# Re-laid token rows (identity and residual columns swapped) and narrower end-of-expert padding writes, issued from one queue

A Trainium2 kernel in raw Bass, reviewed for correctness before it was run.

## The reference

~~~python
import numpy as np
import jax
import jax.numpy as jnp
def _softmax(x, axis=-1):
    return jax.nn.softmax(x, axis=axis)
def _gelu(x):
    return jax.nn.gelu(x, approximate=True)
def _silu(x):
    return jax.nn.silu(x)
def _sigmoid(x):
    return jax.nn.sigmoid(x)
def _layernorm(x, axis=-1, eps=1e-05):
    m = jnp.mean(x, axis=axis, keepdims=True)
    v = jnp.var(x, axis=axis, keepdims=True)
    return (x - m) / jnp.sqrt(v + eps)
def _scatter_add(tgt, idx, src, axis=0):
    return tgt.at[idx].add(src)
def _segment_sum(src, seg, n):
    return jax.ops.segment_sum(src, seg, n)
kernel_name = 'mk_adaln_ffn_d2_seqx_r8_825364'
def setup_inputs(seed: int=0):
    np.random.seed(seed)
    _w = jnp.asarray
    def _rec_inputs():
        import jax
        import jax.numpy as jnp
        _rk = jax.random.key(seed)
        x = -0.000125 + 0.9999 * jax.random.normal(jax.random.fold_in(_rk, 1), (32, 128, 128), jnp.float32)
        _lenS = 128 - jax.random.randint(jax.random.fold_in(_rk, 7), (32,), 0, max(1, 128 // 4) + 1, jnp.int32)
        _lenS2 = 128 - jax.random.randint(jax.random.fold_in(_rk, 8), (32,), 0, max(1, 128 // 4) + 1, jnp.int32)
        condB_deltat = jax.random.uniform(jax.random.fold_in(_rk, 11), (32,), jnp.float32, 0.0, 1.99976)
        itok_B_0_6 = jax.random.randint(jax.random.fold_in(_rk, 12), (32,), 0, 7, jnp.int32)
        return (x, condB_deltat, itok_B_0_6)
    x, condB_deltat, itok_B_0_6 = _rec_inputs()
    def _L0_cond_setup():
        import jax, jax.numpy as jnp
        import numpy as np
        B, F, T = (32, 64, 128)
        key = jax.random.key(seed)
        k1, k2, k3, k4 = jax.random.split(key, 4)
        x = jax.random.normal(k1, (B, 2 * F, T), dtype=jnp.float32)
        delta_t = jax.random.uniform(k2, (B,), dtype=jnp.float32, minval=0.5, maxval=2.0)
        amplitudes = jax.random.uniform(k3, (F,), dtype=jnp.float32, minval=0.7, maxval=1.3)
        frequencies = jax.random.uniform(k4, (F,), dtype=jnp.float32, minval=0.0, maxval=2.0 * np.pi)
        return {'x': x, 'delta_t': delta_t, 'amplitudes': amplitudes, 'frequencies': frequencies}
    _L0_cond_all = _L0_cond_setup()
    _L0_cond_in = {k: v for k, v in _L0_cond_all.items() if k in ('amplitudes', 'frequencies')}
    del _L0_cond_all
    def _L0_ffn_setup():
        import jax, jax.numpy as jnp
        import numpy as np
        D_MODEL = 128
        key = jax.random.key(seed)
        k_x, k_w, k_a1, k_a2 = jax.random.split(key, 4)
        x = jax.random.normal(k_x, (4, 256, D_MODEL), dtype=jnp.float32)
        weight = jax.random.normal(k_w, (D_MODEL, D_MODEL), dtype=jnp.float32) * 0.02
        aux_weight1 = jax.random.normal(k_a1, (D_MODEL, D_MODEL), dtype=jnp.float32) * 0.02
        aux_weight2 = jax.random.normal(k_a2, (D_MODEL, D_MODEL), dtype=jnp.float32) * 0.02
        bias = jnp.zeros((D_MODEL,), dtype=jnp.float32)
        return {'x': x, 'weight': weight, 'aux_weight1': aux_weight1, 'aux_weight2': aux_weight2, 'bias': bias}
    _L0_ffn_all = _L0_ffn_setup()
    _L0_ffn_in = {k: v for k, v in _L0_ffn_all.items() if k in ('weight', 'aux_weight1', 'aux_weight2', 'bias')}
    del _L0_ffn_all
    def _L1_cond_setup():
        import jax, jax.numpy as jnp
        import numpy as np
        N_PROFILES = 8
        HIDDEN = 128
        BOTTLENECK = 128
        EPS = 1e-05
        key = jax.random.key(seed)
        ks = jax.random.split(key, 8)
        B, S, H, K, P = (16, 256, HIDDEN, BOTTLENECK, N_PROFILES)
        down_w = jax.random.normal(ks[0], (P, H, K), dtype=jnp.float32) * (1.0 / np.sqrt(H))
        down_b = jax.random.normal(ks[1], (P, K), dtype=jnp.float32) * 0.01
        up_w = jax.random.normal(ks[2], (P, K, H), dtype=jnp.float32) * (1.0 / np.sqrt(K))
        up_b = jax.random.normal(ks[3], (P, H), dtype=jnp.float32) * 0.01
        ln_g = jnp.ones((P, H), dtype=jnp.float32)
        ln_b = jnp.zeros((P, H), dtype=jnp.float32)
        hidden = jax.random.normal(ks[4], (B, S, H), dtype=jnp.float32)
        profile_ids = jax.random.randint(ks[5], (B,), 0, P)
        return {'hidden': hidden, 'profile_ids': profile_ids, 'down_w': down_w, 'down_b': down_b, 'up_w': up_w, 'up_b': up_b, 'ln_g': ln_g, 'ln_b': ln_b}
    _L1_cond_all = _L1_cond_setup()
    _L1_cond_in = {k: v for k, v in _L1_cond_all.items() if k in ('down_w', 'down_b', 'up_w', 'up_b', 'ln_g', 'ln_b')}
    del _L1_cond_all
    def _L1_ffn_setup():
        import jax, jax.numpy as jnp
        import numpy as np
        D_MODEL, D_FF, N_EXP = (128, 512, 8)
        key = jax.random.key(seed)
        ks = jax.random.split(key, 8)
        s = lambda fan_in: 1.0 / np.sqrt(fan_in)
        x = jax.random.normal(ks[0], (4, 256, D_MODEL), dtype=jnp.float32)
        Wr = jax.random.uniform(ks[1], (N_EXP, D_MODEL), jnp.float32, -s(D_MODEL), s(D_MODEL))
        br = jax.random.uniform(ks[2], (N_EXP,), jnp.float32, -s(D_MODEL), s(D_MODEL))
        W1 = jax.random.uniform(ks[3], (N_EXP, D_FF, D_MODEL), jnp.float32, -s(D_MODEL), s(D_MODEL))
        b1 = jax.random.uniform(ks[4], (N_EXP, D_FF), jnp.float32, -s(D_MODEL), s(D_MODEL))
        W2 = jax.random.uniform(ks[5], (N_EXP, D_MODEL, D_FF), jnp.float32, -s(D_FF), s(D_FF))
        b2 = jax.random.uniform(ks[6], (N_EXP, D_MODEL), jnp.float32, -s(D_FF), s(D_FF))
        return {'x': x, 'Wr': Wr, 'br': br, 'W1': W1, 'b1': b1, 'W2': W2, 'b2': b2}
    _L1_ffn_all = _L1_ffn_setup()
    _L1_ffn_in = {k: v for k, v in _L1_ffn_all.items() if k in ('Wr', 'br', 'W1', 'b1', 'W2', 'b2')}
    del _L1_ffn_all
    return {'x': x, 'condB_deltat': condB_deltat, 'itok_B_0_6': itok_B_0_6, 'L0_cond_amplitudes': _L0_cond_in['amplitudes'], 'L0_cond_frequencies': _L0_cond_in['frequencies'], 'L0_ffn_weight': _L0_ffn_in['weight'], 'L0_ffn_aux_weight1': _L0_ffn_in['aux_weight1'], 'L0_ffn_aux_weight2': _L0_ffn_in['aux_weight2'], 'L0_ffn_bias': _L0_ffn_in['bias'], 'L1_cond_down_w': _L1_cond_in['down_w'], 'L1_cond_down_b': _L1_cond_in['down_b'], 'L1_cond_up_w': _L1_cond_in['up_w'], 'L1_cond_up_b': _L1_cond_in['up_b'], 'L1_cond_ln_g': _L1_cond_in['ln_g'], 'L1_cond_ln_b': _L1_cond_in['ln_b'], 'L1_ffn_Wr': _L1_ffn_in['Wr'], 'L1_ffn_br': _L1_ffn_in['br'], 'L1_ffn_W1': _L1_ffn_in['W1'], 'L1_ffn_b1': _L1_ffn_in['b1'], 'L1_ffn_W2': _L1_ffn_in['W2'], 'L1_ffn_b2': _L1_ffn_in['b2']}
def reference(x, condB_deltat, itok_B_0_6, L0_cond_amplitudes, L0_cond_frequencies, L0_ffn_weight, L0_ffn_aux_weight1, L0_ffn_aux_weight2, L0_ffn_bias, L1_cond_down_w, L1_cond_down_b, L1_cond_up_w, L1_cond_up_b, L1_cond_ln_g, L1_cond_ln_b, L1_ffn_Wr, L1_ffn_br, L1_ffn_W1, L1_ffn_b1, L1_ffn_W2, L1_ffn_b2):
    import jax
    import jax.numpy as jnp
    def _L0_cond_ref(x, delta_t, amplitudes, frequencies):
        import jax, jax.numpy as jnp
        import numpy as np
        B, F, T = (32, 64, 128)
        Bn = x.shape[0]
        Fn = amplitudes.shape[0]
        a = amplitudes[None, :] ** delta_t[:, None]
        ang = frequencies[None, :] * delta_t[:, None]
        c = a * jnp.cos(ang)
        s = a * jnp.sin(ang)
        xr = x.reshape(Bn, Fn, 2, -1)
        x0, x1 = (xr[:, :, 0], xr[:, :, 1])
        out0 = c[..., None] * x0 - s[..., None] * x1
        out1 = s[..., None] * x0 + c[..., None] * x1
        return jnp.stack([out0, out1], axis=2).reshape(x.shape)
    def _L0_ffn_ref(x, weight, aux_weight1, aux_weight2, bias):
        import jax, jax.numpy as jnp
        import numpy as np
        D_MODEL = 128
        h = jnp.einsum('btc,cd->btd', x, weight)
        h = jnp.einsum('btc,cd->btd', h, aux_weight1)
        h = jnp.einsum('btc,cd->btd', h, aux_weight2)
        return jnp.tanh(h + bias)
    def _L1_cond_ref(hidden, profile_ids, down_w, down_b, up_w, up_b, ln_g, ln_b):
        import jax, jax.numpy as jnp
        import numpy as np
        N_PROFILES = 8
        HIDDEN = 128
        BOTTLENECK = 128
        EPS = 1e-05
        Wd = down_w[profile_ids]
        bd = down_b[profile_ids][:, None]
        Wu = up_w[profile_ids]
        bu = up_b[profile_ids][:, None]
        g = ln_g[profile_ids][:, None]
        b = ln_b[profile_ids][:, None]
        z = jax.nn.relu(jnp.einsum('bsh,bhk->bsk', hidden, Wd) + bd)
        y = hidden + jnp.einsum('bsk,bkh->bsh', z, Wu) + bu
        mu = jnp.mean(y, axis=-1, keepdims=True)
        var = jnp.mean(jnp.square(y - mu), axis=-1, keepdims=True)
        return (y - mu) * jax.lax.rsqrt(var + EPS) * g + b
    def _L1_ffn_ref(x, Wr, br, W1, b1, W2, b2):
        import jax, jax.numpy as jnp
        import numpy as np
        D_MODEL, D_FF, N_EXP = (128, 512, 8)
        B, S, D = x.shape
        xf = x.reshape(-1, D)
        logits = xf @ Wr.T + br
        expert_idx = jnp.argmax(logits, axis=-1)
        h = jax.nn.relu(jnp.einsum('td,efd->etf', xf, W1) + b1[:, None, :])
        y = jnp.einsum('etf,edf->etd', h, W2) + b2[:, None, :]
        out = y[expert_idx, jnp.arange(xf.shape[0])]
        return out.reshape(B, S, D)
    x = x + _L0_ffn_ref(_L0_cond_ref(x, condB_deltat, L0_cond_amplitudes, L0_cond_frequencies), L0_ffn_weight, L0_ffn_aux_weight1, L0_ffn_aux_weight2, L0_ffn_bias)
    x = x + _L1_ffn_ref(_L1_cond_ref(x, itok_B_0_6, L1_cond_down_w, L1_cond_down_b, L1_cond_up_w, L1_cond_up_b, L1_cond_ln_g, L1_cond_ln_b), L1_ffn_Wr, L1_ffn_br, L1_ffn_W1, L1_ffn_b1, L1_ffn_W2, L1_ffn_b2)
    return x
_drawn_inputs = setup_inputs
def setup_inputs(seed=0):
    import zlib
    import numpy as np
    out = dict(_drawn_inputs(seed))
    spreads = {'L0_ffn_bias': (0.0, 0.1), 'L1_cond_ln_g': (1.0, 0.2), 'L1_cond_ln_b': (0.0, 0.1)}
    factors = {'L0_cond_amplitudes': 4.64, 'L1_ffn_b1': 2.859}
    for name, (base, spread) in spreads.items():
        noise = np.random.default_rng([zlib.crc32(name.encode()), seed]).standard_normal(out[name].shape)
        drawn = base * np.exp(spread * noise) if base else spread * noise
        out[name] = jnp.asarray(drawn.astype(out[name].dtype))
    for name, factor in factors.items():
        out[name] = (out[name] * factor).astype(out[name].dtype)
    return out
~~~

## The kernel before

This version passed the check below.

Parts that the change does not touch are left out, as marked.

~~~python
from contextlib import ExitStack
import concourse.bass as bass
from concourse import mybir
P = 128
BATCHES = 32
TOKENS = BATCHES * P
EXPERTS = 8
PROFILES = 8
FF = 512
CHUNKS = FF // P
BOTH_HALVES = 6
RES = 6
IDS = 12
BEHIND = 6
PADDED_AT = 3
CATCH_UP = (15, 21, 27)
ADDED_EARLY = 4
GB = 4
GROUPS = BATCHES // GB
GN = GB * P
PART = 2 * GB
PITCH = TOKENS + P
DUMMY = EXPERTS * PITCH
TILES = TOKENS // P + EXPERTS - 1
SOONER = 4
SOON = SOONER * GB - EXPERTS + 1
LATER = TILES - SOON
ROW = 260
ID = 2 * P
NO_TOKEN = float(1 << 20)
CW = 260
ROTS = 3
EP = EXPERTS + P
FOLDS = 2 * PROFILES
PER_BANK = 3
FOLD_STEPS = -(-FOLDS // PER_BANK)
PX1 = EXPERTS + P
PID = EXPERTS + 2 * P
PROW = EXPERTS + ROW
EB = FF + CHUNKS
EW = EB + P
EPS = 1e-5
F32 = mybir.dt.float32
I32 = mybir.dt.int32
BF16 = mybir.dt.bfloat16
ALU = mybir.AluOpType
ACT = mybir.ActivationFunctionType
AX = mybir.AxisListType
TWO_PI_A, TWO_PI_B, TWO_PI_C = 6.28125, 0.0019340515136718750, 1.2556659146e-06
PI_DOWN = 3.1415925
SP, PE, DVE = mybir.EngineType.SP, mybir.EngineType.PE, mybir.EngineType.DVE
ROUND = 1.5 * 2.0 ** 23
def adaln_moe(nc, xT, w0, bias0, waves, prof, cond, wr, br, w1, w2, b2, out):
    rows_d = nc.dram_tensor("expert_rows", (DUMMY + P, ROW), F32).ap()
    out_rows = out.rearrange("b s d -> (b s) d")
    with ExitStack() as ctx:
        def sb(name, shape, dt=F32):
            return ctx.enter_context(nc.sbuf_tensor(name, shape, dt))
        def sem(name):
            return ctx.enter_context(nc.semaphore(name))
        w0_s = sb("w0_s", [P, 3, P])
        t1 = sb("t1", [P, P])
        wp = sb("wp", [P, P])
        bias0_s = sb("bias0_s", [P, 1])
        prof_s = sb("prof_s", [1, BATCHES], I32)
        waves_s = sb("waves_s", [P, 2 + BATCHES])
        amp_s, freq_s, delta_s = waves_s[:, 0:1], waves_s[:, 1:2], waves_s[:, 2:]
        cond_s = sb("cond_s", [P, BATCHES, CW])
        gain_s = sb("gain_s", [P, PROFILES, 2])
        br_s = sb("br_s", [P, EXPERTS])
        w1_s = sb("w1_s", [P, EXPERTS, EW])
        w2_s = sb("w2_s", [P, EXPERTS, CHUNKS, P])
        route_ident = sb("route_ident", [P, EP])
# ... lines 74 to 86 left out
        tau128 = sb("tau128", [1, TILES])
        pad = sb("pad", [P, ROW])
        trig = sb("trig", [P, 7, BATCHES])
        ang, turns, red, cosr, sin_t, cos_t, amp_t = (trig[:, i, :] for i in range(7))
# ... lines 91 to 102 left out
        rstd = sb("rstd", [P, 2, GB])
        payload = sb("payload", [P, BATCHES, PROW])
        top = sb("top", [P, GB])
        tied = sb("tied", [P, GB, EXPERTS])
# ... lines 107 to 124 left out
        esum = sb("esum", [1, TILES])
        pad_row = sb("pad_row", [1, EXPERTS], I32)
        tile_e = sb("tile_e", [1, TILES], I32)
        tile_r = sb("tile_r", [1, TILES], I32)
        rows = sb("rows", [P, 3, ROW])
        ids = sb("ids", [P, IDS], I32)
        zero_i = sb("zero_i", [P, 1], I32)
        tileT = sb("tileT", [P, 3, P])
        stage = sb("stage", [P, 3, EW])
        hT = sb("hT", [P, 3, FF])
        resid = sb("resid", [P, 3, P])
        res = sb("res", [P, RES, P])
        bank = [ctx.enter_context(nc.psum_tensor(f"bank{i}", [P, GN], F32)) for i in range(8)]
# ... lines 138 to 155 left out
        d_late = sem("d_late")
        d_pads = sem("d_pads")
        d_dummy = sem("d_dummy")
        d_rows = [sem(f"d_rows{k}") for k in range(3)]
        d_res = [sem(f"d_res{k}") for k in range(RES)]
        s_const = sem("s_const")
        s_t1 = sem("s_t1")
        s_t1c = sem("s_t1c")
# ... lines 164 to 203 left out
        s_counted = sem("s_counted")
        s_padrow = sem("s_padrow")
        s_table = sem("s_table")
        s_tiles = sem("s_tiles")
# ... lines 208 to 219 left out
        PICKS = 4
        N_CONST = 18
        N_ALL = N_CONST + 1
        block = ctx.enter_context(nc.Block(no_gpsimd_drain=True))
        def loaded(engine, table, first, high, n=3):
            at = slice(first, first + n) if isinstance(first, int) else bass.ds(first, n)
            return nc.values_load_multi_w_load_instructions(
                table[0:1, at], engines=(engine,), min_val=0, max_val=high,
# ... lines 228 to 236 left out
        def _(sp):
            sp.dma_start(waves_s[:, :], waves).then_inc(d_trig, 16)
            sp.dma_start(prof_s[:, :], prof.rearrange("(a n) -> a n", a=1)).then_inc(d_prof, 16)
            sp.dma_start(x1T[:, 0, :], xT[:, 0:GN]).then_inc(d_x[0], 16)
            sp.dma_start(x1T[:, 1, :], xT[:, GN:2 * GN]).then_inc(d_x[1], 16)
            sp.wait_ge(d_prof, 16)
            for g in range(GROUPS):
                profiles = nc.values_load_multi_w_load_instructions(
                    prof_s[0:1, g * GB:(g + 1) * GB], engines=(SP,), min_val=0, max_val=PROFILES - 1)[1]
                for b, p in enumerate(profiles, g * GB):
                    sp.dma_start(cond_s[:, b, :], cond[bass.ds(p, 1), :, :].rearrange("a p c -> (a p) c"))\
                        .then_inc(d_cond[g], 16)
                if g + 2 < GROUPS:
                    sp.dma_start(x1T[:, g + 2, :], xT[:, (g + 2) * GN:(g + 3) * GN]).then_inc(d_x[g + 2], 16)
            sp.dma_start(w1_s[:, :, 0:EB], w1).then_inc(d_experts, 16)
            sp.dma_start(w1_s[:, :, EB:EW], b2.partition_broadcast(P)).then_inc(d_experts, 16)
            sp.dma_start(w2_s[:, :, :, :], w2).then_inc(d_experts, 16)
            def load_rows(k, r):
                sp.dma_start(rows[:, k, :], rows_d[bass.ds(r, P), :]).then_inc(d_rows[k], 16)
            sp.wait_ge(s_tiles, 1)
            starts = loaded(SP, tile_r, 0, DUMMY)
            sp.wait_ge(d_scatter, 16 * SOONER * GB)
            for t in range(3):
                load_rows(t, starts[t])
            def slot_free(tiles_done):
                sp.wait_ge(s_tT, tiles_done)
                sp.wait_ge(s_taken, tiles_done)
                sp.wait_ge(s_resid, tiles_done)
            starts = loaded(SP, tile_r, 3, DUMMY)
            for k in range(3):
                slot_free(k + 1)
                load_rows(k, starts[k])
            starts = loaded(SP, tile_r, 6, DUMMY)
            for k in range(3):
                slot_free(k + 4)
                load_rows(k, starts[k])
                if k == 0:
                    sp.wait_ge(s_padrow, 1)
                    for r in loaded(SP, pad_row, 0, DUMMY - P, EXPERTS // 2):
                        sp.dma_start(rows_d[bass.ds(r, P), :], pad[:, :]).then_inc(d_pads, 16)
            def load_more(first, last):
                with sp.Fori(first, last) as j:
                    starts = loaded(SP, tile_r, j * 3 + 3, DUMMY)
                    for k in range(3):
                        slot_free(j * 3 + (k + 1))
                        load_rows(k, starts[k])
            sp.wait_ge(s_tiles, 2)
            sp.wait_ge(d_late, 16 * (BATCHES - SOONER * GB))
            sp.wait_ge(d_pads, 16 * EXPERTS)
            sp.wait_ge(d_dummy, 16)
            load_more(SOON // 3 - 1, TILES // 3 - 1)
        @block.gpsimd
        def _(pool):
            pool.memset(ident, 0.0).then_inc(s_const, 1)
            pool.memset(swap[:, :], 0.0).then_inc(s_const, 1)
            pool.memset(pad[:, :], 0.0).then_inc(s_const, 1)
            pool.memset(before[:, :], 1.0).then_inc(s_const, 1)
            pool.memset(ones_b[:, :], 1.0).then_inc(s_const, 1)
            pool.memset(neg_half[:, :], -0.5).then_inc(s_const, 1)
            pool.wait_ge(s_const, 6)
            pool.affine_select(out=ident, in_=ident, compare_op=ALU.not_equal, fill=1.0, base=0,
                               pattern=[[-1, P]], channel_multiplier=1).then_inc(s_const, 1)
            pairs = swap[:, :].rearrange("p (f two) -> p f two", two=2)
            pool.affine_select(out=pairs[:, :, 0], in_=pairs[:, :, 0], compare_op=ALU.not_equal, fill=-1.0,
                               base=-1, pattern=[[-2, P // 2]], channel_multiplier=1).then_inc(s_const, 1)
            pool.affine_select(out=pairs[:, :, 1], in_=pairs[:, :, 1], compare_op=ALU.not_equal, fill=1.0,
                               base=0, pattern=[[-2, P // 2]], channel_multiplier=1).then_inc(s_const, 1)
            def amplitudes(part):
                at = slice(part * PART, (part + 1) * PART)
                pool.tensor_tensor(amp_t[:, at], amp_s.broadcast_to((P, PART)), delta_s[:, at], ALU.pow)\
                    .then_inc(s_amp, 1)
            pool.wait_ge(d_trig, 16)
            amplitudes(0)
            amplitudes(1)
            amplitudes(2)
            amplitudes(3)
            def routing_constants():
                pool.affine_select(out=before[:, :], in_=before[:, :], compare_op=ALU.is_gt, fill=0.0, base=0,
                                   pattern=[[1, P]], channel_multiplier=-1).then_inc(s_const, 1)
                pool.memset(pad[:, ID:ID + 1].bitcast(I32), int(NO_TOKEN)).then_inc(s_const, 1)
                pool.iota(falling[:, :, :], pattern=[[0, GB], [-1, EXPERTS]], base=EXPERTS, channel_multiplier=0,
                          allow_small_or_imprecise_dtypes=True).then_inc(s_const, 1)
                pool.iota(area[:, :], pattern=[[PITCH, EXPERTS]], base=0, channel_multiplier=0,
                          allow_small_or_imprecise_dtypes=True).then_inc(s_const, 1)
                pool.iota(tau[:, :], pattern=[[1, TILES]], base=0, channel_multiplier=0,
                          allow_small_or_imprecise_dtypes=True).then_inc(s_const, 1)
                pool.iota(tau128[:, :], pattern=[[P, TILES]], base=0, channel_multiplier=0,
                          allow_small_or_imprecise_dtypes=True).then_inc(s_const, 1)
                pool.memset(payload[:, :, PID:PROW], 0.0).then_inc(s_const, 1)
                pool.memset(ones_8[:, :], 1.0).then_inc(s_const, 1)
                pool.memset(zero_i[:, :], 0).then_inc(s_const, 1)
                pool.wait_ge(s_const, N_CONST)
                pool.iota(payload[:, :, PID].bitcast(I32), pattern=[[P, BATCHES]], base=0, channel_multiplier=1)\
                    .then_inc(s_const, 1)
                pool.dma_start(rows_d[DUMMY:DUMMY + P, :], pad[:, :]).then_inc(d_dummy, 16)
            def add_x(g):
                pool.wait_ge(s_tanh, g + 1)
                pool.wait_ge(s_u, g + 1)
                pool.tensor_tensor(x1T[:, g, :], x1T[:, g, :], tanh_s[:, g % 2, :], ALU.add).then_inc(s_x1T, 1)
            def deviation(g):
                pool.wait_ge(s_var, g + 1)
                pool.tensor_tensor(rstd[:, g % 2, :], vareps[:, g % 2, :], neg_half[:, :], ALU.pow)\
                    .then_inc(s_rstd, 1)
            def scatter(g, batches=range(GB)):
                pool.wait_ge(s_slot, g + 1)
                pool.wait_ge(s_xn, g + 1)
                pool.wait_ge(s_x1c, g + 1)
                pool.wait_ge(s_const, N_ALL)
                for b in (g * GB + i for i in batches):
                    pool.indirect_dma_start(
                        out=rows_d, out_offset=bass.IndirectOffsetOnAxis(ap=slot[:, b:b + 1], axis=0),
                        in_=payload[:, b, EXPERTS:], in_offset=None)\
                        .then_inc(d_scatter if g < SOONER else d_late, 16)
            last_token = pool.to_reg(TOKENS - 1)
            def take_ids(k, i, arrivals):
                pool.wait_ge(d_rows[k], arrivals)
                pool.tensor_tensor(ids[:, i:i + 1], rows[:, k, ID:ID + 1].bitcast(I32), zero_i[:, :], ALU.add)\
                    .then_inc(s_taken, 1)
            def store(k, i):
                pool.indirect_dma_start(
                    out=out_rows, out_offset=bass.IndirectOffsetOnAxis(ap=ids[:, i:i + 1], axis=0),
                    in_=res[:, k, :], in_offset=None, bounds_check=last_token, oob_is_err=False)\
                    .then_inc(d_res[k], 16)
# ... lines 360 to 386 left out
            for t in range(BEHIND, TILES):
                pool.wait_ge(s_res, stored + 1)
                take(t)
                for _ in range(2 if t in CATCH_UP else 1):
                    store_tile(stored)
                    stored += 1
# ... lines 393 to 397 left out
        def _(act):
            act.dma_start(w0_s[:, :, :], w0).then_inc(d_w0, 16)
            act.wait_ge(s_const, 6)
            nc.scalar.activation(warm[:, 0:1], neg_half[:, 0:1], ACT.Sin)
            act.dma_start(bias0_s[:, :], bias0.rearrange("(p a) -> p a", a=1)).then_inc(d_small, 16)
            act.dma_start(wr_s, wr).then_inc(d_small, 16)
            act.dma_start(gain_s[:, :, :], cond[:, :, 2 * P + 2:2 * P + 4].rearrange("p d c -> d p c")).then_inc(d_small, 16)
            act.dma_start(br_s[:, :], br.partition_broadcast(P)).then_inc(d_small, 16)
            act.wait_ge(s_t1, 1)
            nc.scalar.activation(t1[:, :], ps_u[:, 0:P], ACT.Copy).then_inc(s_t1c, 1)
            act.wait_ge(s_wp, 1)
            nc.scalar.activation(wp[:, :], ps_h[:, 0:P], ACT.Copy).then_inc(s_wpc, 1)
            act.wait_ge(s_chain, 6)
            nc.scalar.activation(sin_t, red, ACT.Sin).then_inc(s_sin, 1)
            nc.scalar.activation(cos_t, cosr, ACT.Sin).then_inc(s_sin, 1)
            nc.scalar.activation(warm[:, 1:2], cosr[:, 0:1], ACT.Tanh)
            def cos_part(g):
                act.wait_ge(s_cs, 2 * (g * GB // PART + 1))
                if g >= ROTS:
                    act.wait_ge(s_rot, GB * (g - ROTS + 1))
                for i in range(GB):
                    op = nc.scalar.activation(rot_c[:, g % ROTS, i, :], ident, ACT.Copy,
                                              scale=cs[:, 0, g * GB + i:g * GB + i + 1])
                op.then_inc(s_rotc, 1)
            def copy_u(g):
                act.wait_ge(s_u, g + 1)
                if g >= 2:
                    act.wait_ge(s_h, g - 1)
                nc.scalar.activation(u[:, g % 2, :], ps_u[:, :], ACT.Copy).then_inc(s_uc, 1)
            def tanh(g):
                act.wait_ge(s_h, g + 1)
                if g >= 2:
                    act.wait_ge(s_x1T, g - 1)
                nc.scalar.activation(tanh_s[:, g % 2, :], ps_h[:, :], ACT.Tanh, bias=bias0_s[:, 0:1])\
                    .then_inc(s_tanh, 1)
            def copy_x1(g):
                act.wait_ge(s_x1, g + 1)
                nc.scalar.activation(payload[:, g * GB:(g + 1) * GB, PX1:PID],
                                     ps_x1[:, :].rearrange("p (b d) -> p b d", b=GB), ACT.Copy).then_inc(s_x1c, 1)
            def relu_z(g):
                act.wait_ge(s_z, g + 1)
                if g >= 2:
                    act.wait_ge(s_y, g - 1)
                for b in range(g * GB, g * GB + GB):
                    op = nc.scalar.activation(zT[:, g % 2, cols(b)], ps_z[:, cols(b)], ACT.Relu,
                                              bias=cond_s[:, b, 2 * P:2 * P + 1])
                op.then_inc(s_zc, 1)
            def copy_fold(k):
                n = min(PER_BANK, FOLDS - PER_BANK * k)
                act.wait_ge(s_fold, k + 1)
                nc.scalar.activation(fold[:, PER_BANK * k:PER_BANK * k + n, :].rearrange("p n c -> p (n c)"),
                                     ps_fold[k % 3][:, 0:n * EP], ACT.Copy).then_inc(s_foldc, 1)
            def copy_tile(k, tiles_done):
                act.wait_ge(s_tT, tiles_done)
                nc.scalar.activation(tileT[:, k, :], ps_t[:, k * P:(k + 1) * P], ACT.Copy).then_inc(s_tTc, 1)
            def relu_lo(k, tiles_done):
                act.wait_ge(s_hlo, tiles_done)
                for c in range(CHUNKS // 2):
                    op = nc.scalar.activation(hT[:, k, c * P:(c + 1) * P], ps_lo[:, c * P:(c + 1) * P],
                                              ACT.Relu, bias=stage[:, k, FF + c:FF + c + 1])
                op.then_inc(s_hloc, 1)
            def relu_all(t):
                act.wait_ge(s_hhi, t + 1)
                for c in range(CHUNKS // 2, CHUNKS):
                    op = nc.scalar.activation(hT[:, t % 3, c * P:(c + 1) * P], ps_hi[:, c * P:(c + 1) * P],
                                              ACT.Relu, bias=stage[:, t % 3, FF + c:FF + c + 1])
                op.then_inc(s_hhic, 1)
            act.wait_ge(d_small, 64)
            for stage_name, g in in_turn({"u": 0, "cos": -1, "tanh": 0, "z": 1, "x1": 1}):
                if stage_name == "z":
                    act.wait_ge(d_cond[g], 16 * GB)
                if (stage_name, g) != ("cos", 0):
                    {"u": copy_u, "tanh": tanh, "x1": copy_x1, "z": relu_z, "cos": cos_part}[stage_name](g)
                if (stage_name, g) == ("x1", 0):
                    for k in range(3):
                        copy_fold(k)
                if (stage_name, g) == ("tanh", 2):
                    for k in range(3, FOLD_STEPS):
                        copy_fold(k)
            act.wait_ge(s_tiles, 1)
            act.wait_ge(d_experts, 48)
            for t, e in enumerate(loaded(mybir.EngineType.Activation, tile_e, 0, EXPERTS - 1)):
                nc.scalar.activation(stage[:, t, :], w1_s[:, bass.ds(e, 1), :].rearrange("p a f -> p (a f)"),
                                     ACT.Copy).then_inc(s_stage, 1)
            copy_tile(0, 1)
            for t in range(BOTH_HALVES):
                relu_lo(t % 3, t + 1)
                relu_all(t)
                copy_tile((t + 1) % 3, t + 2)
                if t == PADDED_AT:
                    act.wait_ge(s_padrow, 1)
                    for r in loaded(mybir.EngineType.Activation, pad_row, EXPERTS // 2, DUMMY - P, EXPERTS // 2):
                        act.dma_start(rows_d[bass.ds(r, P), :], pad[:, :]).then_inc(d_pads, 16)
            for t in range(BOTH_HALVES, BOTH_HALVES + 2):
                relu_lo(t % 3, t + 1)
                copy_tile((t + 1) % 3, t + 2)
            with act.Fori(BOTH_HALVES // 3, TILES // 3 - 1) as j:
                for k in range(3):
                    relu_lo((k + 2) % 3, j * 3 + (k + 3))
                    copy_tile(k, j * 3 + (k + 4))
            relu_lo((TILES - 1) % 3, TILES)
        @block.tensor
        def _(pe):
            def keep_clock(bank_free, n):
                for _ in range(n):
                    nc.tensor.matmul(bank_free[:, 0:P], ones_b[:, :], ones_b[:, :], start=True, stop=True)
            pe.wait_ge(s_const, 6)
            keep_clock(ps_z, 24)
            pe.wait_ge(d_w0, 16)
            nc.tensor.matmul(ps_u[:, 0:P], w0_s[:, 1, :], w0_s[:, 2, :], start=True, stop=True).then_inc(s_t1, 1)
            keep_clock(ps_z, 4)
            pe.wait_ge(s_t1c, 1)
            nc.tensor.matmul(ps_h[:, 0:P], w0_s[:, 0, :], t1[:, :], start=True, stop=True).then_inc(s_wp, 1)
            keep_clock(ps_z, 6)
            pe.wait_ge(s_wpc, 1)
            pe.wait_ge(s_const, 9)
            def mul_w(g):
                pe.wait_ge(d_x[g], 16)
                if g >= 1:
                    pe.wait_ge(s_uc, g)
                if g >= 2:
                    pe.wait_ge(s_x1c, g - 1)
# ... lines 520 to 567 left out
            def fold_profiles(k):
# ... lines 569 to 572 left out
                for i, p in enumerate(range(PER_BANK * k, min(PER_BANK * (k + 1), FOLDS))):
                    op = nc.tensor.matmul(ps_fold[k % 3][:, i * EP:(i + 1) * EP],
                                          centre[:, :] if p < PROFILES else ones_f[:, :],
                                          scaled[:, p, :], start=True, stop=True)
                op.then_inc(s_fold, 1)
            def centred(g):
                pe.wait_ge(s_yc, GB * (g + 1))
                if g == 0:
                    pe.wait_ge(d_prof, 16)
                    pe.wait_ge(s_foldc, FOLD_STEPS)
                else:
                    pe.wait_ge(s_xn, g)
                profiles = loaded(PE, prof_s, g * GB, PROFILES - 1, GB)
                for i, p in enumerate(profiles):
                    op = nc.tensor.matmul(ps_xn[i], yT[:, g % 2, i * P:(i + 1) * P],
                                          fold[:, bass.ds(p, 1), :].rearrange("p a c -> p (a c)"),
                                          start=True, stop=True)
                op.then_inc(s_folded, 1)
            def prefix(g):
                pe.wait_ge(s_onehot, g + 1)
                pe.wait_ge(s_const, N_CONST)
                if g >= 1:
                    pe.wait_ge(s_slot, g)
# ... lines 596 to 611 left out
            def turn_tile(k, arrivals):
                pe.wait_ge(d_rows[k], arrivals)
                nc.tensor.transpose(ps_t[:, k * P:(k + 1) * P], rows[:, k, 0:P], ident).then_inc(s_tT, 1)
            def hidden(k, tiles_ready, read=None):
                pe.wait_ge(s_stage, tiles_ready)
                pe.wait_ge(s_tTc, tiles_ready)
                for half, used, done in ((ps_lo, s_hloc, s_hlo), (ps_hi, s_hhic, s_hhi)):
                    if read is not None:
                        pe.wait_ge(used, read)
                    for c in range(CHUNKS // 2) if half is ps_lo else range(CHUNKS // 2, CHUNKS):
                        op = nc.tensor.matmul(half[:, c * P:(c + 1) * P], stage[:, k, c * P:(c + 1) * P],
                                              tileT[:, k, :], start=True, stop=True)
                    op.then_inc(done, 1)
            def output(k, e, tiles_ready, freed=None):
# ... lines 626 to 629 left out
                for c in range(CHUNKS):
                    w2_e = w2_s[:, bass.ds(e, 1), c, :].rearrange("p a d -> p (a d)")
                    op = nc.tensor.matmul(ps_out[k][:, 0:P], hT[:, k, c * P:(c + 1) * P], w2_e,
                                          start=(c == 0), stop=(c == CHUNKS - 1))
# ... lines 634 to 637 left out
            for stage_name, g in in_turn({"up": 2, "u": 0, "xn": 3, "h": 0, "z": 1, "prefix": 4, "x1": 1, "yr": 2}):
# ... lines 639 to 645 left out
                if (stage_name, g) == ("xn", GROUPS - 1):
                    expert = loaded(PE, tile_e, 0, EXPERTS - 1)
                    pe.wait_ge(d_experts, 48)
                    pe.wait_ge(s_x1c, GROUPS)
# ... lines 650 to 669 left out
            def load_expert(t):
                return loaded(PE, tile_e, t, EXPERTS - 1, 1)[0]
            e = load_expert(3)
            for t in range(3, TILES - 3):
# ... lines 674 to 689 left out
        def _(dve):
# ... lines 691 to 718 left out
            def build_rot(g, i):
                if i == 0:
                    if g == 0:
                        dve.wait_ge(s_rotc0, 1)
                    else:
                        dve.wait_ge(s_rotc, g)
                    dve.wait_ge(s_cs, 2 * (g * GB // PART + 1))
# ... lines 726 to 743 left out
            def moments(g):
# ... lines 745 to 748 left out
                if g == 0:
                    dve.wait_ge(d_prof, 16)
                profiles_of[g] = loaded(DVE, prof_s, g * GB, PROFILES - 1, GB)
                for i in range(GB):
                    dve.wait_ge(s_stats, GB * g + i + 1)
# ... lines 754 to 774 left out
            def normalise(g):
# ... lines 776 to 779 left out
                for i, p in enumerate(profiles_of[g]):
                    shift = fold[:, PROFILES:, :][:, bass.ds(p, 1), :].rearrange("p a c -> p (a c)")
                    op = nc.vector.scalar_tensor_tensor(out=payload[:, g * GB + i, 0:EP], in0=ps_xn[i],
                                                        scalar=rstd[:, g % 2, i:i + 1], in1=shift,
                                                        op0=ALU.mult, op1=ALU.add)
# ... lines 785 to 787 left out
            def pick(g, part):
                logits = payload[:, g * GB:(g + 1) * GB, 0:EXPERTS]
                if part == 0:
                    dve.wait_ge(s_xn, g + 1)
                    if g >= 2:
                        dve.wait_ge(s_pre, g - 1)
                else:
                    dve.wait_ge(s_pick, PICKS * g + part)
                if part == 0:
# ... lines 797 to 801 left out
                elif part == 3:
                    op = nc.vector.tensor_reduce(first[:, :], tied[:, :, :], AX.X, ALU.max)
                else:
                    op = nc.vector.tensor_tensor(onehot[:, g % 2, :, :], falling[:, :, :], wide(first[:, :]),
                                                 ALU.is_equal)
# ... lines 807 to 809 left out
            def count(g, part):
                if part == 0:
                    dve.wait_ge(s_onehot, g + 1)
                    nc.vector.tensor_reduce(groupsum[:, :], onehot[:, g % 2, :, :].rearrange("p b e -> p e b"),
                                            AX.X, ALU.add).then_inc(s_groupsum, 1)
                else:
                    dve.wait_ge(s_groupsum, g + 1)
                    nc.vector.tensor_tensor(seen[:, (g + 1) % 2, :], seen[:, g % 2, :], groupsum[:, :], ALU.add)\
# ... lines 818 to 823 left out
            def find_slot(g, part):
# ... lines 825 to 831 left out
                elif part == 1:
                    dve.wait_ge(s_place, 2 * g + 1)
                    nc.vector.tensor_tensor(place[:, :, :], place[:, :, :], onehot[:, g % 2, :, :], ALU.mult)\
                        .then_inc(s_place, 1)
                else:
                    dve.wait_ge(s_place, 2 * g + 2)
                    with nc.allow_low_precision(reason="row numbers are integers below 2**24"):
# ... lines 839 to 897 left out
            def later_tiles(part):
# ... lines 899 to 906 left out
                    table(nc.vector.scalar_tensor_tensor(out=jump[:, :], in0=nt[:, :], scalar=-float(P),
                                                         in1=step_up[:, :], op0=ALU.mult, op1=ALU.add))
                    running_sum()
                elif part == 4:
                    is_past(LATER)
                elif part == 5:
                    jumps(LATER)
                elif part == 6:
                    jumped(LATER)
                elif part == 7:
                    table(nc.vector.scalar_tensor_tensor(out=tsum[:, 0:LATER], in0=tsum[:, 0:LATER],
                                                         scalar=taken_0[:, 0:1], in1=tau128[:, 0:LATER],
                                                         op0=ALU.add, op1=ALU.add))
                elif part == 8:
                    nc.vector.tensor_scalar(tile_r[:, SOON:TILES], tsum[:, 0:LATER], float(DUMMY), None, ALU.min)\
                        .then_inc(s_tiles, 1)
                elif part == 9:
                    experts_past(LATER)
                else:
                    nc.vector.tensor_scalar(tile_e[:, SOON:TILES], esum[:, 0:LATER], float(EXPERTS - 1), None,
                                            ALU.min).then_inc(s_experts, 1)
            def stage_expert(k, e):
                nc.vector.tensor_scalar(stage[:, k, :], w1_s[:, bass.ds(e, 1), :].rearrange("p a f -> p (a f)"),
                                        1.0, None, ALU.mult).then_inc(s_stage, 1)
            def residual(k, arrivals, staged, freed=None):
                dve.wait_ge(d_rows[k], arrivals)
                dve.wait_ge(s_stage, staged)
                if freed is not None:
                    dve.wait_ge(s_res, freed)
                nc.vector.tensor_tensor(resid[:, k, :], rows[:, k, P:2 * P], stage[:, k, EB:EW], ALU.add)\
                    .then_inc(s_resid, 1)
            def relu_hi(k, tiles_done):
                dve.wait_ge(s_hhi, tiles_done)
                for c in range(CHUNKS // 2, CHUNKS):
                    op = nc.vector.tensor_scalar(hT[:, k, c * P:(c + 1) * P], ps_hi[:, c * P:(c + 1) * P],
                                                 stage[:, k, FF + c:FF + c + 1], 0.0, ALU.add, ALU.max)
                op.then_inc(s_hhic, 1)
            def front_step(t, between=lambda part: None):
                routed, added, built, normed = t - 4, t - 2, t + 1, t - 3
                routing, adding = 0 <= routed < GROUPS, 0 <= added < GROUPS
                building, norming = 0 <= built < GROUPS, 0 <= normed < GROUPS
                if norming:
                    moments(normed)
                if routing:
                    if routed == 0:
                        dve.wait_ge(s_const, N_CONST)
                        dve.wait_ge(d_small, 64)
                    pick(routed, 0)
                if norming:
                    add_eps(normed)
                for part in range(1, 6):
                    if routing and part < 5:
                        pick(routed, part)
                    between(part - 1)
                    if adding and part < 5:
                        add_y(added, part - 1)
                if t in (1, 2):
                    tables(t + 1)
                if building:
# ... lines 966 to 986 left out
            def result(k, home, tiles_done, stored=None):
                dve.wait_ge(s_out, tiles_done)
                dve.wait_ge(s_resid, tiles_done)
                if stored is not None:
                    dve.wait_ge(d_res[home], stored)
                nc.vector.tensor_tensor(res[:, home, :], ps_out[k][:, 0:P], resid[:, k, :], ALU.add)\
                    .then_inc(s_res, 1)
            def step(t, e, between=lambda i: None):
# ... lines 995 to 1003 left out
                if t >= 1:
                    result((t - 1) % 3, (t - 1) % RES, t, 16 * ((t - 1) // RES) if t > RES else None)
                between(2)
                if t + 1 < TILES:
                    residual((t + 1) % 3, 16 * ((t + 1) // 3 + 1), t + 2, t - 1 if t >= 2 else None)
            tables(0)
            dve.wait_ge(s_cs, 2)
            dve.wait_ge(s_const, 9)
            for i in range(GB):
                op = nc.vector.tensor_scalar(rot_c[:, 0, i, :], ident, cs[:, 0, i:i + 1], None, ALU.mult)
# ... lines 1014 to 1031 left out
            add_eps(last)
            expert = loaded(DVE, tile_e, 3, EXPERTS - 1)
            residual(0, 16, 1)
            step(0, expert[0])
# ... lines 1036 to 1045 left out
            for part in range(3):
                find_slot(last, part)
            nc.vector.tensor_tensor(pad_row[:, :], ps_cnt[0:1, :], area[0:1, :], ALU.add).then_inc(s_padrow, 1)
            for part in range(4):
                later_tiles(part)
            expert = loaded(DVE, tile_e, 6, EXPERTS - 1)
            step(3, expert[0], lambda i: later_tiles(4 + i))
            step(4, expert[1], lambda i: later_tiles(7 + i) if i < 2 else None)
            step(5, expert[2], lambda i: later_tiles(9 + i) if i < 2 else None)
            dve.wait_ge(s_experts, 1)
            step(6, loaded(DVE, tile_e, 9, EXPERTS - 1)[0])
            with dve.Fori(1, (TILES - 5) // RES) as j:
                for i in range(RES):
                    relu_hi((i + 1) % 3, j * RES + (i + 2))
                    if i % 3 == 0:
                        expert = loaded(DVE, tile_e, j * RES + (i + 4), EXPERTS - 1)
                    dve.wait_ge(s_hloc, j * RES + (i + 2))
                    dve.wait_ge(s_hhic, j * RES + (i + 2))
# ... lines 1064 to 1068 left out
            for t in range((TILES - 5) // RES * RES + 1, TILES):
                if t % 3 == 1 and t + 3 < TILES:
                    expert = loaded(DVE, tile_e, t + 3, EXPERTS - 1, min(3, TILES - 3 - t))
                step(t, expert[(t - 1) % 3] if t + 3 < TILES else None)
            result((TILES - 1) % 3, (TILES - 1) % RES, TILES, 16 * ((TILES - 1) // RES))
def kernel(**inputs):
    import numpy as np
    import concourse.bacc as _bacc
    from concourse import mybir as _mybir
    from concourse.bass_utils import run_bass_kernel_spmd as _run
    a = {k: np.asarray(v) for k, v in inputs.items()}
# ... lines 1080 to 1099 left out
    for name, v in laid.items():
        v = np.ascontiguousarray(v)
        arrays[f"in_{name}"] = v
        args.append(nc.dram_tensor(f"in_{name}", v.shape, _mybir.dt.from_np(v.dtype), kind="ExternalInput").ap())
    args.append(nc.dram_tensor("out_0", (BATCHES, P, P), _mybir.dt.float32, kind="ExternalOutput").ap())
# ... lines 1105 to 1108 left out
~~~

## The change

Each routed row now holds the normalised activations, then the token number with three zero columns, then the residual. The two fields a padding row needs, zero activations and an out-of-range token number, thus form one contiguous prefix. The eight padding writes carry only that prefix, about half the bytes. All eight are issued from the SP queue in two batches between tile loads, which takes the padding branch out of the ScalarE stream.

~~~diff
--- before.py
+++ after.py
@@ -11,9 +11,8 @@
 BOTH_HALVES = 6
 RES = 6
 IDS = 12
 BEHIND = 6
-PADDED_AT = 3
 CATCH_UP = (15, 21, 27)
 ADDED_EARLY = 4
 GB = 4
 GROUPS = BATCHES // GB
@@ -25,18 +24,19 @@
 SOONER = 4
 SOON = SOONER * GB - EXPERTS + 1
 LATER = TILES - SOON
 ROW = 260
-ID = 2 * P
+ID = P
+X1 = P + 4
 NO_TOKEN = float(1 << 20)
 CW = 260
 ROTS = 3
 EP = EXPERTS + P
 FOLDS = 2 * PROFILES
 PER_BANK = 3
 FOLD_STEPS = -(-FOLDS // PER_BANK)
-PX1 = EXPERTS + P
-PID = EXPERTS + 2 * P
+PX1 = EXPERTS + X1
+PID = EXPERTS + ID
 PROW = EXPERTS + ROW
 EB = FF + CHUNKS
 EW = EB + P
 EPS = 1e-5
@@ -271,10 +271,11 @@
                 slot_free(k + 4)
                 load_rows(k, starts[k])
                 if k == 0:
                     sp.wait_ge(s_padrow, 1)
-                    for r in loaded(SP, pad_row, 0, DUMMY - P, EXPERTS // 2):
-                        sp.dma_start(rows_d[bass.ds(r, P), :], pad[:, :]).then_inc(d_pads, 16)
+                    ends = loaded(SP, pad_row, 0, DUMMY - P, EXPERTS)
+                for e in range(0, 4) if k == 0 else range(4, EXPERTS) if k == 1 else ():
+                    sp.dma_start(rows_d[bass.ds(ends[e], P), 0:X1], pad[:, 0:X1]).then_inc(d_pads, 16)
             def load_more(first, last):
                 with sp.Fori(first, last) as j:
                     starts = loaded(SP, tile_r, j * 3 + 3, DUMMY)
                     for k in range(3):
@@ -321,9 +322,9 @@
                 pool.iota(tau[:, :], pattern=[[1, TILES]], base=0, channel_multiplier=0,
                           allow_small_or_imprecise_dtypes=True).then_inc(s_const, 1)
                 pool.iota(tau128[:, :], pattern=[[P, TILES]], base=0, channel_multiplier=0,
                           allow_small_or_imprecise_dtypes=True).then_inc(s_const, 1)
-                pool.memset(payload[:, :, PID:PROW], 0.0).then_inc(s_const, 1)
+                pool.memset(payload[:, :, PID:PX1], 0.0).then_inc(s_const, 1)
                 pool.memset(ones_8[:, :], 1.0).then_inc(s_const, 1)
                 pool.memset(zero_i[:, :], 0).then_inc(s_const, 1)
                 pool.wait_ge(s_const, N_CONST)
                 pool.iota(payload[:, :, PID].bitcast(I32), pattern=[[P, BATCHES]], base=0, channel_multiplier=1)\
@@ -431,9 +432,9 @@
                 nc.scalar.activation(tanh_s[:, g % 2, :], ps_h[:, :], ACT.Tanh, bias=bias0_s[:, 0:1])\
                     .then_inc(s_tanh, 1)
             def copy_x1(g):
                 act.wait_ge(s_x1, g + 1)
-                nc.scalar.activation(payload[:, g * GB:(g + 1) * GB, PX1:PID],
+                nc.scalar.activation(payload[:, g * GB:(g + 1) * GB, PX1:PROW],
                                      ps_x1[:, :].rearrange("p (b d) -> p b d", b=GB), ACT.Copy).then_inc(s_x1c, 1)
             def relu_z(g):
                 act.wait_ge(s_z, g + 1)
                 if g >= 2:
@@ -483,12 +484,8 @@
             for t in range(BOTH_HALVES):
                 relu_lo(t % 3, t + 1)
                 relu_all(t)
                 copy_tile((t + 1) % 3, t + 2)
-                if t == PADDED_AT:
-                    act.wait_ge(s_padrow, 1)
-                    for r in loaded(mybir.EngineType.Activation, pad_row, EXPERTS // 2, DUMMY - P, EXPERTS // 2):
-                        act.dma_start(rows_d[bass.ds(r, P), :], pad[:, :]).then_inc(d_pads, 16)
             for t in range(BOTH_HALVES, BOTH_HALVES + 2):
                 relu_lo(t % 3, t + 1)
                 copy_tile((t + 1) % 3, t + 2)
             with act.Fori(BOTH_HALVES // 3, TILES // 3 - 1) as j:
@@ -932,9 +929,9 @@
                 dve.wait_ge(d_rows[k], arrivals)
                 dve.wait_ge(s_stage, staged)
                 if freed is not None:
                     dve.wait_ge(s_res, freed)
-                nc.vector.tensor_tensor(resid[:, k, :], rows[:, k, P:2 * P], stage[:, k, EB:EW], ALU.add)\
+                nc.vector.tensor_tensor(resid[:, k, :], rows[:, k, X1:ROW], stage[:, k, EB:EW], ALU.add)\
                     .then_inc(s_resid, 1)
             def relu_hi(k, tiles_done):
                 dve.wait_ge(s_hhi, tiles_done)
                 for c in range(CHUNKS // 2, CHUNKS):
~~~

## The check

The check is the build for the chip, then a run in the instruction-level simulator with its race detector on. The run must end, and the outputs must be finite and agree with the reference within bounds. The ways it can end:

A. it passes
B. a data race: two accesses to the same memory (SBUF, PSUM or DRAM) that nothing orders, a PSUM bank conflict among them
C. a semaphore race: a wait that different increments can meet, or an increment or clear that is not ordered with a wait and can change what the wait sees
D. deadlock or hang: instructions wait on each other for ever, whether the build finds the cycle, the simulator stops, or the run times out
E. NaN or inf turns up in an output or on the way
F. wrong values: finite, but they differ from the reference by more than the check allows
G. a read of memory that was never written or still holds another tile's data, or an access out of bounds
H. the build refuses the kernel: no space, an operand or instruction that the hardware rules do not allow, or a check of the builder such as low-precision accumulation
I. the chip stops the program with an error

## The review, before the run

**Layout.** `ID = P` is 128, `X1 = P + 4` is 132 and `ROW` is 260, so the residual fills 132:260, 128 columns. In the payload, `PID` is 136, `PX1` is 140 and `PROW` is 268.
- `normalise` writes 0:136, the memset and iota cover 136:140, and `copy_x1` writes 140:268. The three are disjoint and complete.
- The scatter reads `payload[:, b, EXPERTS:]`, all 260 columns, behind `s_xn`, `s_x1c` and `s_const` at `N_ALL`. Token rows are whole.
- The consumers agree: transpose on 0:P, `take_ids` on `ID`, `residual` on `X1:ROW`.
- The pad's token number follows `ID` to column 128, inside the prefix 0:132.

**Semaphores.** `d_pads` now gets 4 increments of 16 at k=0 and 4 at k=1. That is 128, matching `sp.wait_ge(d_pads, 16 * EXPERTS)`. No ScalarE increment remains. The `s_const` total is unchanged at 18 plus 1.

**Deadlock.** SP reaches `sp.wait_ge(s_padrow, 1)` after `slot_free(4)`. VectorE issues `residual` for tile 3 during step 2, ahead of the `pad_row` write. It does not need tile 7 or the pads before that write. The second batch waits for `slot_free(5)`, which step 3 supplies from a tile already loaded. No cycle is found.

**Races.** The pads cover rows `area + count` to `area + count + P`, past every scattered slot of that expert. The largest start is 7·4224 + 4096 = 33664 = `DUMMY - P`, so they stay in bounds. The first nine tiles are full from 16 batches, since 16 tiles of tokens over 8 experts leave at least 9 complete ones. They are therefore disjoint from the pad rows. Later loads wait for `d_late`, `d_pads` and `d_dummy`. SP reads `pad` after `s_padrow`, and VectorE had waited for `s_const` at 18 before raising it.

**Registers.** `ends` holds eight values beside three `starts`, where four were held before. This is a small build risk.

**Initialisation: the place that deserves the least trust.** The pad write is `rows_d[bass.ds(ends[e], P), 0:X1]`, but the load is still `rows_d[bass.ds(r, P), :]`, all 260 columns. `expert_rows` is an internal DRAM tensor. In a padding row, columns 132:260 now have no writer: the scatter never names those rows, and the dummy write covers only `DUMMY` onward.

Any expert whose count is not a multiple of 128 has such rows in its last tile. There are 39 tiles for 4096 tokens, so 896 row positions are padding or dummy. Partial tiles are almost certain.

The simulator fills unwritten memory with NaN. The load from tile 9 onward therefore brings NaN into `rows[:, k, X1:ROW]`. `residual` adds `b2` to it and writes NaN into `resid`, and `result` carries it into `res`.

The token number 1<<20 exceeds `last_token`, so the store drops those rows and `out` should stay finite. The transpose sees only the zeroed 0:P columns, so the NaN does not spread to other tokens. On final values alone the scheme is harmless.

It fails if the simulator objects to a non-finite operand or result along the way. The code zeroes the three filler columns of `payload`, which nothing but DMA ever reads. The earlier version also padded whole rows. Both fit a run in which unwritten data may not be moved or computed on. The first complaint would come at the tile load or at the `residual` addition. It could be reported as a NaN or as an unwritten read.

**Numerics.** Real tokens see the same arithmetic as before. The token number's bits viewed as float are tiny finite values.

Chances: A 27%, B 3%, C 1%, D 2%, E 37%, F 2%, G 25%, H 2%, I 1%.

Forecast: E

## The result

The version produced NaN or inf.

~~~text
NonfiniteError: expert_rows has 2176 nan elements, 6.538461538461539%
~~~

## The repair

A later version passed the same check. Against the failing version:

~~~diff
--- before.py
+++ after.py
@@ -19,29 +19,28 @@
 GN = GB * P
 PART = 2 * GB
 PITCH = TOKENS + P
 DUMMY = EXPERTS * PITCH
 TILES = TOKENS // P + EXPERTS - 1
 SOONER = 4
 SOON = SOONER * GB - EXPERTS + 1
 LATER = TILES - SOON
 ROW = 260
-ID = P
-X1 = P + 4
+ID = 2 * P
 NO_TOKEN = float(1 << 20)
 CW = 260
 ROTS = 3
 EP = EXPERTS + P
 FOLDS = 2 * PROFILES
 PER_BANK = 3
 FOLD_STEPS = -(-FOLDS // PER_BANK)
-PX1 = EXPERTS + X1
-PID = EXPERTS + ID
+PX1 = EXPERTS + P
+PID = EXPERTS + 2 * P
 PROW = EXPERTS + ROW
 EB = FF + CHUNKS
 EW = EB + P
 EPS = 1e-5
 F32 = mybir.dt.float32
 I32 = mybir.dt.int32
 BF16 = mybir.dt.bfloat16
 ALU = mybir.AluOpType
 ACT = mybir.ActivationFunctionType
@@ -268,19 +267,19 @@
                 load_rows(k, starts[k])
             starts = loaded(SP, tile_r, 6, DUMMY)
             for k in range(3):
                 slot_free(k + 4)
                 load_rows(k, starts[k])
                 if k == 0:
                     sp.wait_ge(s_padrow, 1)
                     ends = loaded(SP, pad_row, 0, DUMMY - P, EXPERTS)
                 for e in range(0, 4) if k == 0 else range(4, EXPERTS) if k == 1 else ():
-                    sp.dma_start(rows_d[bass.ds(ends[e], P), 0:X1], pad[:, 0:X1]).then_inc(d_pads, 16)
+                    sp.dma_start(rows_d[bass.ds(ends[e], P), :], pad[:, :]).then_inc(d_pads, 16)
             def load_more(first, last):
                 with sp.Fori(first, last) as j:
                     starts = loaded(SP, tile_r, j * 3 + 3, DUMMY)
                     for k in range(3):
                         slot_free(j * 3 + (k + 1))
                         load_rows(k, starts[k])
             sp.wait_ge(s_tiles, 2)
             sp.wait_ge(d_late, 16 * (BATCHES - SOONER * GB))
             sp.wait_ge(d_pads, 16 * EXPERTS)
@@ -317,19 +316,19 @@
                 pool.memset(pad[:, ID:ID + 1].bitcast(I32), int(NO_TOKEN)).then_inc(s_const, 1)
                 pool.iota(falling[:, :, :], pattern=[[0, GB], [-1, EXPERTS]], base=EXPERTS, channel_multiplier=0,
                           allow_small_or_imprecise_dtypes=True).then_inc(s_const, 1)
                 pool.iota(area[:, :], pattern=[[PITCH, EXPERTS]], base=0, channel_multiplier=0,
                           allow_small_or_imprecise_dtypes=True).then_inc(s_const, 1)
                 pool.iota(tau[:, :], pattern=[[1, TILES]], base=0, channel_multiplier=0,
                           allow_small_or_imprecise_dtypes=True).then_inc(s_const, 1)
                 pool.iota(tau128[:, :], pattern=[[P, TILES]], base=0, channel_multiplier=0,
                           allow_small_or_imprecise_dtypes=True).then_inc(s_const, 1)
-                pool.memset(payload[:, :, PID:PX1], 0.0).then_inc(s_const, 1)
+                pool.memset(payload[:, :, PID:PROW], 0.0).then_inc(s_const, 1)
                 pool.memset(ones_8[:, :], 1.0).then_inc(s_const, 1)
                 pool.memset(zero_i[:, :], 0).then_inc(s_const, 1)
                 pool.wait_ge(s_const, N_CONST)
                 pool.iota(payload[:, :, PID].bitcast(I32), pattern=[[P, BATCHES]], base=0, channel_multiplier=1)\
                     .then_inc(s_const, 1)
                 pool.dma_start(rows_d[DUMMY:DUMMY + P, :], pad[:, :]).then_inc(d_dummy, 16)
             def add_x(g):
                 pool.wait_ge(s_tanh, g + 1)
                 pool.wait_ge(s_u, g + 1)
@@ -427,19 +426,19 @@
                 nc.scalar.activation(u[:, g % 2, :], ps_u[:, :], ACT.Copy).then_inc(s_uc, 1)
             def tanh(g):
                 act.wait_ge(s_h, g + 1)
                 if g >= 2:
                     act.wait_ge(s_x1T, g - 1)
                 nc.scalar.activation(tanh_s[:, g % 2, :], ps_h[:, :], ACT.Tanh, bias=bias0_s[:, 0:1])\
                     .then_inc(s_tanh, 1)
             def copy_x1(g):
                 act.wait_ge(s_x1, g + 1)
-                nc.scalar.activation(payload[:, g * GB:(g + 1) * GB, PX1:PROW],
+                nc.scalar.activation(payload[:, g * GB:(g + 1) * GB, PX1:PID],
                                      ps_x1[:, :].rearrange("p (b d) -> p b d", b=GB), ACT.Copy).then_inc(s_x1c, 1)
             def relu_z(g):
                 act.wait_ge(s_z, g + 1)
                 if g >= 2:
                     act.wait_ge(s_y, g - 1)
                 for b in range(g * GB, g * GB + GB):
                     op = nc.scalar.activation(zT[:, g % 2, cols(b)], ps_z[:, cols(b)], ACT.Relu,
                                               bias=cond_s[:, b, 2 * P:2 * P + 1])
                 op.then_inc(s_zc, 1)
@@ -924,19 +923,19 @@
                                             ALU.min).then_inc(s_experts, 1)
             def stage_expert(k, e):
                 nc.vector.tensor_scalar(stage[:, k, :], w1_s[:, bass.ds(e, 1), :].rearrange("p a f -> p (a f)"),
                                         1.0, None, ALU.mult).then_inc(s_stage, 1)
             def residual(k, arrivals, staged, freed=None):
                 dve.wait_ge(d_rows[k], arrivals)
                 dve.wait_ge(s_stage, staged)
                 if freed is not None:
                     dve.wait_ge(s_res, freed)
-                nc.vector.tensor_tensor(resid[:, k, :], rows[:, k, X1:ROW], stage[:, k, EB:EW], ALU.add)\
+                nc.vector.tensor_tensor(resid[:, k, :], rows[:, k, P:2 * P], stage[:, k, EB:EW], ALU.add)\
                     .then_inc(s_resid, 1)
             def relu_hi(k, tiles_done):
                 dve.wait_ge(s_hhi, tiles_done)
                 for c in range(CHUNKS // 2, CHUNKS):
                     op = nc.vector.tensor_scalar(hT[:, k, c * P:(c + 1) * P], ps_hi[:, c * P:(c + 1) * P],
                                                  stage[:, k, FF + c:FF + c + 1], 0.0, ALU.add, ALU.max)
                 op.then_inc(s_hhic, 1)
             def front_step(t, between=lambda part: None):
                 routed, added, built, normed = t - 4, t - 2, t + 1, t - 3
~~~

## Which parts matter

Each of these was run through the same check:

- only the part of the repair at lines 37 to 38 (from `PX1 = EXPERTS + X1`) of the failing version: was refused by the build ("AssertionError: Memset output 0 (payload) has a count below 1 in its access pattern [[8576, 128], [268, 32], [1, 0]] ([step, count] per dimension): it is an empty slice. Skip the instruction when the slice is empty (on trn2 a count of 0 can hang the engine's next instruction) /   line 1102, in kernel: adaln_moe(nc, *args) /   line 289, in adaln_moe: @block.gpsimd")
- only the part of the repair at lines 277 to 277 (from `sp.dma_start(rows_d[bass.ds(ends[e], P), 0:X1], pad[:, 0:X1]).then_inc`) of the failing version: passed the check
- only the part of the repair at lines 326 to 326 (from `pool.memset(payload[:, :, PID:PX1], 0.0).then_inc(s_const, 1)`) of the failing version: failed with a data race ("RaceCondition: Single-core race (core 0) / WRITE(payload) without proper synchronization with prior op WRITE(payload) which is Pool instruction #27, but this WRITE is only synchronized with Pool instructions through #19. / Prior Instruction I-757 :  PL Memset out=[dt.float32@payload_set+136:[[8576, 128], [268, 32], [1, 132]]] mode=Const constant=0  update:S[s_const]++1")
- only the part of the repair at lines 436 to 436 (from `nc.scalar.activation(payload[:, g * GB:(g + 1) * GB, PX1:PROW],`) of the failing version: was refused by the build ("AssertionError: activation free size mismatch: AP[0] has 0 elements per partition, AP[1] has 512 elements per partition /   line 1102, in kernel: adaln_moe(nc, *args) /   line 398, in adaln_moe: @block.scalar")
- only the part of the repair at lines 933 to 933 (from `nc.vector.tensor_tensor(resid[:, k, :], rows[:, k, X1:ROW], stage[:, k`) of the failing version: produced NaN or inf, as before

## Why

**The fault.** The change narrows the padding write but not the load that reads the same rows. The new write is `sp.dma_start(rows_d[bass.ds(ends[e], P), 0:X1], pad[:, 0:X1])`, and `X1 = P + 4` makes it 132 columns wide. The load is still `sp.dma_start(rows[:, k, :], rows_d[bass.ds(r, P), :])`, with `ROW = 260` columns.

A row behind an expert's last token therefore gets columns 0:132 from the padding write and nothing in 132:260. The scatter writes whole rows, but only at token slots. The dummy write covers only `DUMMY:DUMMY + P`. The old version padded with `pad[:, :]`, so every loaded column had a writer.

**The arithmetic of the message.** The tool reports "expert_rows has 2176 nan elements, 6.538461538461539%". Dividing 2176 by that percentage gives 33280, which is 128 × 260. That is one tile load, not the whole tensor of 33920 rows.

The columns without a writer number 260 − 132 = 128, and 2176 / 128 = 17. The reported tile thus holds 111 token rows and 17 padding rows. The tensor named is the DRAM source `expert_rows`. The complaint is about what the load reads, ahead of the addition in `residual`.

The first nine tiles come from 16 batches, or 2048 tokens over 8 experts. At most 8 × 127 of these can fall outside full tiles, so at least nine tiles are full. Those nine loads meet no padding row. The reported load must therefore be one in `load_more(SOON // 3 - 1, TILES // 3 - 1)`. It had already waited for `d_late`, `d_pads` and `d_dummy`, so the missing data is not a matter of order: no instruction writes those columns.

**What removes it.** The run with only line 277 changed back to `rows_d[bass.ds(ends[e], P), :], pad[:, :]` passed. It keeps the new layout and all eight writes on the SP queue. `pad` is zeroed whole and then given its token number, so the padding rows' residual columns become zero. This is a cure: the unwritten bytes no longer exist in any row that is loaded.

**What has nothing to do with it.** The rest of the repair restores the old column order, and the passing run shows it is not needed. Its pieces are also not independent.
- With only lines 37 to 38 restored, `PX1` is 136 and `PID` is 264, so the memset's slice `PID:PX1` is empty and the build refuses it.
- With only line 326 restored, the memset spans payload columns 136:268. That overlaps the residual columns 140:268 which `copy_x1` writes, and the detector reports a write against a write. The message does not name the second writer; `copy_x1` is the likely one.
- With only line 436 restored, the slice `PX1:PID` is 140:136, hence empty, and the build refuses it.
- With only line 933 restored, the run fails as before, because the load still reads the unwritten columns.

Issuing the pads from SP instead of partly from ScalarE is also not involved. The repair keeps it.

**Not settled.** The message gives neither the expert nor the loop trip of the load. Narrowing the load as well would not help as it stands, since one load serves token and padding rows alike. Whether the final output alone would have agreed with the reference is not run.

## On a chip

By the code, probably only the checker objects: leftover DRAM bytes would enter `resid` and `res` for padding rows only, and `store` drops those rows through `bounds_check=last_token, oob_is_err=False`, since their token number is 1<<20. The transpose takes only columns 0:P, which are zeroed, so other tokens are not touched. This rests on the code; no run on a chip is shown.

## The review in hindsight

The forecast E was right. The deciding step was setting the width of the write against the width of the read: "In a padding row, columns 132:260 now have no writer". The review then listed the other writers of `expert_rows` and ruled out both the scatter and the dummy write.

It also argued that the loaded tiles almost certainly contain such rows, with 39 tiles for 4096 tokens leaving 896 positions that are padding or dummy. It placed the first possible failure at "the load from tile 9 onward". The count of 17 rows × 128 columns in a 128 × 260 read fits this exactly.

It saw that the bounds check keeps the values out of `out`, and did not let that close the case. It kept 27% for a pass and 25% for an unwritten read. That hedge was about whether and how the simulator would report the NaN, which the code alone does not settle. Of its two candidate places, the tile load was the one reported.

## What to carry to other kernels

When a change narrows a write, list every read of the same rows and compare column ranges; each column still read needs a writer. A value that is later thrown away by a bounds check still fails here, because the simulator fills unwritten memory with NaN and checks what a DMA reads, not only the outputs. When the tool gives a count and a percentage, divide the count by the percentage: the quotient is the number of elements the figure refers to, and comparing it with the shapes in the code can tell a single load from the whole tensor, as it did here.
